# A change to a kernel

A Trainium2 kernel in Tile for eight cores. Each change is traced through the code before it is run; then its result is given, and at the end why.

## The inputs

From the reference program:

~~~python
kernel_name = 'mk_adaln_d1_jaxref_r8_401119'
_drawn_inputs = setup_float32
def setup_float32(seed: int=0):
    np.random.seed(seed)
    _w = jnp.asarray
    def _L0_attn_setup():
        import jax, jax.numpy as jnp
        import numpy as np
        B, SQ, H = (2, 256, 256)
        NH = 16
        HN = H // NH
        key = jax.random.key(0)
        ks = jax.random.split(key, 6)
        query = jax.random.normal(ks[0], (B, SQ, H), dtype=jnp.float32)
        k_in = jax.random.normal(ks[1], (B, SQ, H), dtype=jnp.float32)
        v_in = jax.random.normal(ks[2], (B, SQ, H), dtype=jnp.float32)
        Wqkv = jax.random.normal(ks[3], (3 * H, H), dtype=jnp.float32) * (1.0 / np.sqrt(H))
        Wproj = jax.random.normal(ks[4], (H, H), dtype=jnp.float32) * (1.0 / np.sqrt(H))
        bproj = jnp.zeros((H,), dtype=jnp.float32)
        return {'query': query, 'key': k_in, 'value': v_in, 'Wqkv': Wqkv, 'Wproj': Wproj, 'bproj': bproj}
    _L0_attn_in = _L0_attn_setup()
    def _L0_ffn_setup():
        import jax, jax.numpy as jnp
        import numpy as np
        TOP_K = 2
        key = jax.random.key(0)
        ks = jax.random.split(key, 4)
        G, S, F, E, H = (4, 256, 256, 8, 256)
        return {'x': jax.random.normal(ks[0], (G, S, F), dtype=jnp.float32), 'router_logits': jax.random.normal(ks[1], (F, E), dtype=jnp.float32) * 0.02, 'gating_einsum': jax.random.normal(ks[2], (E, 2, H, F), dtype=jnp.float32) * 0.02, 'linear': jax.random.normal(ks[3], (E, H, F), dtype=jnp.float32) * 0.02, 'per_expert_scale': jnp.ones((E,), dtype=jnp.float32), 'router_scale': jnp.ones((F,), dtype=jnp.float32)}
    _L0_ffn_in = _L0_ffn_setup()
    _L0_c = _w((lambda *s: np.random.randn(*s).astype(np.float32) * 0.05)(4, 256))
    _L0_wmod = _w((lambda *s: np.random.randn(*s).astype(np.float32) * 0.05)(256, 6 * 256) * 256 ** (-0.5))
    _d = {'L0_attn_query': _L0_attn_in['query'], 'L0_attn_key': _L0_attn_in['key'], 'L0_attn_value': _L0_attn_in['value'], 'L0_attn_Wqkv': _L0_attn_in['Wqkv'], 'L0_attn_Wproj': _L0_attn_in['Wproj'], 'L0_attn_bproj': _L0_attn_in['bproj'], 'L0_ffn_router_logits': _L0_ffn_in['router_logits'], 'L0_ffn_gating_einsum': _L0_ffn_in['gating_einsum'], 'L0_ffn_linear': _L0_ffn_in['linear'], 'L0_ffn_per_expert_scale': _L0_ffn_in['per_expert_scale'], 'L0_ffn_router_scale': _L0_ffn_in['router_scale'], 'L0_c': _L0_c, 'L0_wmod': _L0_wmod}
    _x0 = _d['L0_attn_query']
    _d['L0_attn_query'] = jax.random.normal(jax.random.fold_in(jax.random.key(0), 1), (4, 512, 256), dtype=_x0.dtype)
    del _x0
    return _d
def setup_float32(seed=0):
    import zlib
    import numpy as np
    out = dict(_drawn_inputs(seed))
    spreads = {'L0_attn_bproj': (0.0, 0.326),
     'L0_ffn_per_expert_scale': (1.0, 0.6),
     'L0_ffn_router_scale': (1.0, 0.6)}
    factors = {'L0_ffn_router_logits': 8.0, 'L0_ffn_gating_einsum': 8.0, 'L0_ffn_linear': 8.0}
    for name, (base, spread) in spreads.items():
        noise = np.random.default_rng([zlib.crc32(name.encode()), seed]).standard_normal(out[name].shape)
        drawn = base * np.exp(spread * noise) if base else spread * noise
        out[name] = jnp.asarray(drawn.astype(out[name].dtype))
    for name, factor in factors.items():
        out[name] = (out[name] * factor).astype(out[name].dtype)
    return out
def setup_inputs():
    return {k: jnp.asarray(v).astype(jnp.bfloat16) for k, v in setup_float32(0).items()}
~~~

## The kernel

This version passes the check below. Lines that stand in the diff are not repeated here, as marked.

~~~python
import concourse.bass as bass
import concourse.tile as tile
from concourse import mybir
from concourse.masks import make_identity
from concourse.replica_groups import get_cc_xor_peer_info
BF = mybir.dt.bfloat16
F32 = mybir.dt.float32
U32 = mybir.dt.uint32
# ... lines 9 to 14 stand in the diff
    base = arm.logical - arm.logical % 8
    total = 0
    for r in range(1, 8):
        p = get_cc_xor_peer_info(base + r, r, node_id_4=arm.node_id_4)
        total += bin(p.peer_dma_mask).count("1")
    return total
def kernel(tc, ins, outs):
    nc = tc.nc
    with (
        tc.sbuf_pool(name="sb", bufs=1) as sb,
        tc.sbuf_pool(name="wk", bufs=2) as wk,
        tc.psum_pool(name="psS", bufs=2) as psS,
        tc.psum_pool(name="psT", bufs=2) as psT,
        tc.psum_pool(name="psC", bufs=2) as psC,
        tc.manual_schedule(),
    ):
        _body(tc, nc, ins, outs, sb, wk, psS, psT, psC)
# ... lines 32 to 41 stand in the diff
    c4 = T("c4", [4, 256], BF)
    S.dma_start(out=c4[:], in_=ins["L0_c"][:, :])
    load_x(0)
    wm = T("wm", [128, 2, 1536], BF)
    wmod = ins["L0_wmod"].rearrange("(c p) n -> p c n", p=128)
    xT = T("xT", [128, 4, 2, 512], BF)
    def load_xT(b):
# ... lines 49 to 68 stand in the diff
    load_x(3)
    load_xT(3)
    SY.dma_start(out=wm[:, :, 512:1536], in_=wmod[:, :, 512:1536])
    xo = T("xo", [128, 2, 256], BF)
    SY.dma_start(
        out=xo[:],
        in_=x[bass.ds(bq, 1), bass.ds(half * 256, 256), :].rearrange("o (t p) f -> p (o t) f", p=128),
    )
    wp = T("wp", [128, 2, 256], BF)
    SY.dma_start(out=wp[:], in_=ins["L0_attn_Wproj"].rearrange("(c p) n -> p c n", p=128))
    wg = T("wg", [128, 8, 2, 512], BF)
    wl = T("wl", [128, 8, 2, 256], BF)
    ge = ins["L0_ffn_gating_einsum"].rearrange("e g h f -> e (g h) f")
    for e in range(8):
        SY.dma_start_transpose(out=wg[:, e, :, :], in_=ge[e])
    for j in range(2):
        SY.dma_start(out=wl[:, 4 * j : 4 * j + 4], in_=ins["L0_ffn_linear"][4 * j : 4 * j + 4].rearrange("e (c p) f -> p e c f", p=128))
    ident = T("ident", [128, 128], BF)
    make_identity(nc, ident[:])
    wT = T("wT", [128, 2, 384], BF)
    V.memset(wT[:], 0.0)
    cen = T("cen", [128, 2, 256], BF)
    V.memset(cen[:], -1.0 / 256)
    for c in range(2):
        V.tensor_tensor(cen[:, c, 128 * c : 128 * c + 128], ident[:], cen[:, c, 128 * c : 128 * c + 128], ALU.add)
    Vs = T("Vs", [128, 4, 4, 4, 17], BF)
    V.memset(Vs[:], 1.0)
    ones = T("ones", [128, 128], BF)
    V.memset(ones[:], 1.0)
    eps5 = T("eps5", [128, 1])
    V.memset(eps5[:], 1e-5)
    onesf = T("onesf", [128, 128])
    G.memset(onesf[:], 1.0)
    econst = T("econst", [128, 1])
    G.memset(econst[:], E_)
    mhalf = T("mhalf", [128, 4])
    G.memset(mhalf[:], -0.5)
    iota8 = T("iota8", [128, 8])
    G.iota(iota8[:], [[1, 8]], channel_multiplier=0, allow_small_or_imprecise_dtypes=True)
    bp = T("bp", [128, 2, 1], BF)
    bpb = T("bpb", [128, 256], BF)
    rl = T("rl", [128, 2, 8], BF)
    rs = T("rs", [128, 2, 1], BF)
    pes = T("pes", [128, 8], BF)
    with nc.allow_non_contiguous_dma(reason="tiny vectors"):
        G.dma_start(out=rs[:], in_=ins["L0_ffn_router_scale"].rearrange("(c p o) -> p c o", p=128, o=1))
        G.dma_start(out=rl[:], in_=ins["L0_ffn_router_logits"].rearrange("(c p) e -> p c e", p=128))
# ... lines 116 to 126 stand in the diff
    def stats(b, ts=range(4)):
        for t in ts:
            V.bn_stats(st[b][:, t, :], xs[:, b, t, :])
    def rst(b, act):
        for t in range(4):
            V.bn_aggr(mv[b][:, t, :], st[b][:, t, :])
        if act:
            S.activation(rstd[b][:, :, 0], mv[b][:, :, 1], AF.Ln, bias=eps5[:])
            S.activation(rsb[b][:], rstd[b][:, :, 0], AF.Exp, scale=-0.5)
            S.activation(rstd[b][:, :, 0], rstd[b][:, :, 0], AF.Exp, scale=-0.5)
        else:
            V.tensor_scalar(rstd[b][:, :, 0], mv[b][:, :, 1], 1e-5, None, ALU.add)
# ... lines 139 to 153 stand in the diff
        if eng is S:
            S.copy(Wb[:, b], pwb[:, :, 0:320])
# ... lines 156 to 179 stand in the diff
    pcf = pc[:].rearrange("p c k -> p (c k)")
    S.activation(ec[:], pcf, AF.Exp, scale=-1.0)
    V.tensor_scalar(ec[:], ec[:], 1e30, 1.0, ALU.min, ALU.add)
    V.reciprocal(ec[:], ec[:])
    sc = T("sc", [128, 8])
    V.tensor_tensor(sc[:], ec[:], pcf, ALU.mult)
    schl = T("schl", [128, 2, 2, 4], BF)
    scv = sc[:].rearrange("p (c k) -> p c k", c=2)
    V.tensor_copy(schl[:, :, 0, :], scv)
# ... lines 189 to 195 stand in the diff
    sa = T("modA", [128, 4, 4])
    V.tensor_copy(sa[:], pm[:, :, 4:8])
    V.tensor_tensor(sa[:], sa[:], pm[:, :, 0:4], ALU.add)
    ca1 = T("ca1", [128, 2, 4])
# ... lines 200 to 206 stand in the diff
    for j, k in enumerate((1, 0)):
        S.copy(wT[:, :, 128 * j : 128 * j + 128].rearrange("p c (i d) -> p c i d", i=4)[:, :, :, 0:16], pw[:, k].rearrange("p c (i d) -> p c i d", i=4))
    S.copy(wT[:, :, 256:384].rearrange("p c (j v) -> p c j v", j=2), pw[:, 2].unsqueeze(2).to_broadcast([128, 2, 2, 64]))
# ... lines 210 to 216 stand in the diff
        P.matmul(pqb[:, 4:8], wT[:, c, 256:384], sab[:, c, :], start=(c == 0), stop=(c == 1))
    qb = T("qb", [128, 4])
    vb = T("vb", [128, 2, 1])
    S.copy(qb[:], pqb[:, 0:4])
    for j in range(2):
        S.copy(vb[64 * j : 64 * j + 64, :, 0], pqb[64 * j : 64 * j + 64, 4:8].rearrange("p (c j) -> p c j", j=2)[:, :, j])
    qkv_q(0)
    wmodb(1, S)
    stats(1)
    rst(1, False)
    units = [(0, 0), (0, 1), (1, 0), (1, 1), (2, 0), (3, 0), (2, 1), (3, 1)]
    PTs = {}
    pctx = {}
# ... lines 230 to 237 stand in the diff
                P.matmul(
                    ps[:, h, 128 * kc : 128 * kc + 128],
                    KT[32 * i : 32 * i + 16, b, 128 * kc : 128 * kc + 128],
                    QT[32 * i : 32 * i + 16, b, 128 * qt : 128 * qt + 128],
                    start=True, stop=True,
                )
        S.activation(PTs[k][:, 2 * hp : 2 * hp + 2].rearrange("p h k q -> p h (k q)"), ps[:], AF.Exp, scale=0.25)
# ... lines 245 to 261 stand in the diff
        V.tensor_scalar(tmp, g, 0.0, 0.5, ALU.is_ge, ALU.subtract)
        V.tensor_scalar(o, g, -1.0, None, ALU.mult)
        V.tensor_tensor(o, o, g, ALU.max)
        V.scalar_tensor_tensor(o, o, 0.25, tmp, ALU.max, ALU.mult)
    modB = T("modB", [128, 8, 1])
    ga = T("ga", [128, 2, 1])
    gtmp = T("gtmp", [128, 2, 1])
    cb1 = T("cb1", [128, 2, 1])
    sbm = modB
    gab = T("gab", [128, 256])
    gbb = T("gbb", [128, 256])
    gt1 = T("gt1", [128, 256])
# ... lines 274 to 280 stand in the diff
        V.tensor_copy(modB[:], pm2[:, :, 1:2])
        V.tensor_tensor(modB[:], modB[:], pm2[:, :, 0:1], ALU.add)
        clampsign(ga[:], modB[:, 0:2, :], gtmp[:])
        G.tensor_scalar(cb1[:], modB[:, 4:6, :], 1.0, None, ALU.add)
# ... lines 285 to 291 stand in the diff
                P.matmul(pgb[:], schl[:, c, hl, bass.ds(pbq, 1)].to_broadcast([128, 128]), wm[:, c, col : col + 256], start=(n == 0), stop=(n == 3))
                n += 1
        clampsign(o, pgb[:], gt1[:])
# ... lines 295 to 301 stand in the diff
        V.tensor_tensor(WpT[:, :, 0:256], pwp[:], gab[:].unsqueeze(1).to_broadcast([128, 2, 256]), ALU.mult)
        G.tensor_tensor(bgab[:], bpb[:], gab[:], ALU.mult)
        for t in range(2):
            G.tensor_tensor(xob[:, t], bgab[:], xo[:, t], ALU.add)
    rsl = T("rsl", [128, 2, 1])
    RA = T("RA", [128, 2, 16])
    R0 = T("R0", [128, 2, 8])
    R1 = T("R1", [128, 2, 8])
    R1h = T("R1h", [128, 2, 2, 8], BF)
    R2 = T("R2", [128, 2, 8])
    R2h = T("R2h", [128, 2, 2, 8], BF)
    RB = T("RB", [128, 2, 8])
    prs = T("prs", [128, 16])
    xoT = T("xoT", [128, 2, 256], BF)
    xr = T("xr", [128, 2, 8])
    pesf = T("pesf", [128, 8])
    def prepC():
        G.tensor_scalar(rsl[:], rs[:], 1.0 / 16, None, ALU.mult)
        for c in range(2):
            G.tensor_scalar(R0[:, c], rl[:, c], rsl[:, c], None, ALU.mult)
# ... lines 322 to 328 stand in the diff
        V.scalar_tensor_tensor(R1[:], prs[:, 0:8].unsqueeze(1).to_broadcast([128, 2, 8]), -1.0 / 256, RA[:, :, 0:8], ALU.mult, ALU.add)
        G.tensor_copy(R1h[:, :, 0, :], R1[:])
        G.tensor_tensor(R1h[:, :, 1, :], R1[:], R1h[:, :, 0, :], ALU.subtract)
        for c in range(2):
            G.tensor_scalar(R2[:, c], R1[:, c], ga[:, c], None, ALU.mult)
# ... lines 334 to 346 stand in the diff
                for hl in range(2):
                    P.matmul(prw[:, c, :], wp[:, fc, 128 * c : 128 * c + 128], R2h[:, fc, hl, :], start=(n == 0), stop=(n == 3))
                    n += 1
        for t in range(2):
            for c in range(2):
                P.matmul(prw[:, 2 + t, :], onesf[:], RB[:, c], start=(c == 0), stop=False)
            n = 0
            for c in range(2):
                for hl in range(2):
                    P.matmul(prw[:, 2 + t, :], xoT[:, c, 128 * t : 128 * t + 128], R1h[:, c, hl, :], start=False, stop=(n == 3))
                    n += 1
        V.tensor_copy(WpT[:, :, 256:264], prw[:, 0:2])
        V.tensor_tensor(WpT[:, :, 264:272], prw[:, 0:2], WpT[:, :, 256:264], ALU.subtract)
        V.tensor_copy(xr[:], prw[:, 2:4])
    x2 = T("x2", [128, 2, 256])
    h2T = T("h2T", [128, 2, 2, 128], BF)
# ... lines 363 to 371 stand in the diff
        st2, mv2, ve, r2 = W1("st2", n=6), W1("mv2", n=2), W1("ve"), W1("r2")
        V.bn_stats(st2[:], x2[:, qt])
        V.bn_aggr(mv2[:], st2[:])
        V.tensor_scalar(ve[:], mv2[:, 1:2], 1e-5, None, ALU.add)
        G.tensor_tensor(r2[:], ve[:], mhalf[:, 0:1], ALU.pow)
        lg = W1("lg", n=8)
        V.tensor_tensor(lg[:], py[:, 256:264], xr[:, qt], ALU.add)
# ... lines 379 to 385 stand in the diff
            S.activation(h2T[:, qt, 0, :], pt[:, 0, :], AF.Identity, bias=sbm[:, 2], scale=cb1[:, 0])
        else:
            V.tensor_scalar(h2T[:, qt, 0, :], pt[:, 0, :], cb1[:, 0], sbm[:, 2], ALU.mult, ALU.add)
        V.tensor_scalar(h2T[:, qt, 1, :], pt[:, 1, :], cb1[:, 1], sbm[:, 3], ALU.mult, ALU.add)
        ch[qt] = (lg, r2)
    def chain_b(qt):
        lg, r2 = ch[qt]
        V.scalar_tensor_tensor(lg[:], lg[:], r2[:], prs[:, 8:16], ALU.mult, ALU.add)
        m8, i8, i8f = W1("m8", n=8), W1("i8", U32, 8), W1("i8f", n=2)
        hsq = W1("hsq", BF, 256)
# ... lines 396 to 402 stand in the diff
        ms, rr, dl, ee, w1, w2 = W1("ms"), W1("rr"), W1("dl"), W1("ee"), W1("w1"), W1("w2")
        V.tensor_scalar(ms[:], pss[:, 0:1], 1.0 / 256, 1e-6, ALU.mult, ALU.add)
        G.tensor_tensor(rr[:], ms[:], mhalf[:, 0:1], ALU.pow)
        A, B = W1("A", n=8), W1("B", n=8)
        V.scalar_tensor_tensor(A[:], iota8[:], i8f[:, 0:1], pesf[:], ALU.is_equal, ALU.mult)
        V.scalar_tensor_tensor(B[:], iota8[:], i8f[:, 1:2], pesf[:], ALU.is_equal, ALU.mult)
        ch[qt] = (m8, rr, dl, ee, w1, w2, A, B)
    def chain_c(qt):
        m8, rr, dl, ee, w1, w2, A, B = ch[qt]
        V.tensor_scalar(dl[:], m8[:, 1:2], m8[:, 0:1], rr[:], ALU.subtract, ALU.mult)
        G.tensor_tensor(ee[:], econst[:], dl[:], ALU.pow)
    def chain_d(qt):
        m8, rr, dl, ee, w1, w2, A, B = ch[qt]
        V.tensor_scalar(w1[:], ee[:], 1.0, None, ALU.add)
        V.reciprocal(w1[:], w1[:])
        V.tensor_tensor(w2[:], w1[:], ee[:], ALU.mult)
        V.tensor_scalar(A[:], A[:], w1[:], None, ALU.mult)
# ... lines 420 to 448 stand in the diff
            for c in range(2):
                k = ep * 4 + e1 * 2 + c
                P.matmul(pas[qt][:], a2[:, e1, c, :], wl[:, 2 * ep + e1, c, :], start=(k == 0), stop=(k == 15))
    def fin(qt):
        yo = W1("yo", n=256)
        V.scalar_tensor_tensor(yo[:], pas[qt][:], 2.0, gbb[:], ALU.mult, ALU.mult)
# ... lines 455 to 460 stand in the diff
            for arm in tc.SwitchCoreId([mybir.EngineType.Pool], n=128):
# ... lines 462 to 473 stand in the diff
    score(0, 0)
    score(0, 1)
    bc(1)
    score(1, 0)
    qkv_k(1)
    qkv_q(1)
    score(1, 1)
    pv(0)
    wmodb(2, V)
    stats(2)
    rst(2, False)
    score(2, 0)
    pv(1)
    bc(2)
    score(2, 1)
    qkv_k(2)
    qkv_q(2)
    wmodb(3, V)
    stats(3)
    rst(3, False)
    score(3, 0)
    prepA()
    pv(2)
    score(3, 1)
    bc(3)
    score(4, 0)
    pv(3)
    qkv_k(3)
    qkv_q(3)
    score(4, 1)
    gate_bc(gab[:], 512)
    G.tensor_scalar(gab[:], gab[:], 2.0, None, ALU.mult)
    prepB()
    score(5, 0)
    pv(4)
    prepC()
    score(5, 1)
    ctxfin(0, 0)
    prepD()
    score(6, 0)
    pv(5)
    ctxfin(0, 1)
    score(6, 1)
    chain_a(0, False)
    gate_bc(gbb[:], 1280)
    score(7, 0)
    pv(6)
    ctxfin(1, 0)
    for q in range(2):
# ... lines 523 to 529 stand in the diff
    chain_c(0)
    gate(0, 1)
    chain_a(1, True)
    chain_d(0)
    lin(0, 0)
    gate(0, 2)
    lin(0, 1)
    chain_b(1)
    gate(0, 3)
    chain_c(1)
    lin(0, 2)
    lin(0, 3)
    gate(1, 0)
    fin(0)
    chain_d(1)
    send(0)
    gate(1, 1)
    lin(1, 0)
    gate(1, 2)
    lin(1, 1)
    gate(1, 3)
    lin(1, 2)
# ... lines 552 to 554 stand in the diff
~~~

## The check

Each version is built for the chip and then run in the instruction-level simulator with its race detector on. The run must end, and the outputs must be finite and agree with the reference within bounds. A version can fail by a data race, a semaphore race, a deadlock, NaN or inf, wrong values, a read of memory that it has not written, or a refusal by the build. The simulator fills memory that was never written with NaN and refuses most reads of bytes that still belong to an earlier tile. Tile gives a tile its slot at its first write; tiles of one tag take their slots in the order in which the code first writes them, while other ready work may be reordered; a deadlock over slots is found when the kernel is built. The race detector takes semaphore waits and drains, with what follows from them, as order. Queue order serves between TensorE's matmuls and transposes, except in the row-tile case below; on another engine it does not order a compute instruction's write after an earlier compute instruction's read, whatever the distance. It also counts as data races, when nothing orders them, two engines on one PSUM bank and 32-partition quadrant, reads included; two matmuls from different row tiles of one tiling mode into one bank and quadrant; and two Pool instructions in which different Q7 cores both read or both write the same 16 partitions, the cores being counted from each operand's start partition. A wait on an engine's compute instruction covers its earlier compute instructions. Most reads of SBUF or PSUM bytes last written under another tensor's name are refused, padding included.

## Change 1, to the kernel above

~~~diff
--- before.py
+++ after.py
@@ -9,6 +9,181 @@
 ALU = mybir.AluOpType
 AF = mybir.ActivationFunctionType
 E_ = 2.718281828459045
+class _Op:
+    __slots__ = ("eng", "fn", "dur", "lat", "reads", "writes", "dma", "preds", "succs", "level", "idx", "start", "end")
+class _Plan:
+    def __init__(self):
+        self.ops, self.tags, self.of_tile = [], {}, {}
+    def tile(self, pool, shape, dt, name, tag=None, bufs=2, own=False):
+        kw = {"tag": tag} if tag else {}
+        if own:
+            kw["bufs"] = bufs
+        t = pool.tile(shape, dt, name=name, **kw)
+        lst = self.tags.setdefault((id(pool), tag or name), [])
+        lst.append(t[:].name)
+        self.of_tile[t[:].name] = (lst, len(lst) - 1, bufs)
+        return t
+    @staticmethod
+    def region(a):
+        dims = list(a.ap)
+        pstride, pn = dims[0]
+        if not isinstance(a.offset, int):
+            return (a.name, 0, 128, 0, 1 << 30)
+        p0 = a.offset // pstride if pstride else 0
+        f0 = a.offset - p0 * pstride
+        span = sum(s * (n - 1) for s, n in dims[1:]) + 1
+        esz = 4 if a.dtype in (F32, U32) else 2
+        return (a.name, p0, p0 + pn, f0 * esz, (f0 + span) * esz)
+    @staticmethod
+    def hit(x, y):
+        return x[0] == y[0] and x[1] < y[2] and y[1] < x[2] and x[3] < y[4] and y[3] < x[4]
+    def add(self, eng, fn, dur, lat, reads, writes, dma=None):
+        o = _Op()
+        o.eng, o.fn, o.dur, o.lat, o.dma = eng, fn, dur, lat, dma
+        o.reads, o.writes = reads, writes
+        o.preds, o.succs, o.idx = {}, [], len(self.ops)
+        self.ops.append(o)
+        return o
+    def engine(self, nc_eng, name):
+        plan = self
+        class E:
+            def __getattr__(self, m):
+                def call(*a, **k):
+                    plan.record(nc_eng, name, m, a, k)
+                return call
+        return E()
+    def record(self, nc_eng, eng, m, a, k):
+        aps = [v for v in list(a) + list(k.values()) if hasattr(v, "ap") and hasattr(v, "offset")]
+        out = k["out"] if "out" in k else a[0]
+        ins_ = [v for v in aps if v is not out]
+        onchip = [v for v in ins_ if str(v.space).find("DRAM") < 0]
+        writes = [self.region(out)] if str(out.space).find("DRAM") < 0 else []
+        reads = [self.region(v) for v in onchip]
+        if m == "matmul" and not k.get("start", True):
+            reads += writes
+        n = 1
+        for d in out.shape[1:]:
+            n *= d
+        psum = any("PS" in str(v.space).upper() for v in aps)
+        f32 = any(v.dtype in (F32, U32) for v in aps if v.shape[1:] and v.shape[-1] > 1)
+        nptr = sum(1 for v in ins_ if v.free_size() == 1)
+        dma = None
+        if "dma" in m:
+            size = n * out.shape[0] * 2
+            dma = max(size / 345e3, 0.02) if "transpose" not in m else size / 292e3
+            dur, lat = 0.45, 0.9
+            if eng == "Pool":
+                dur = 0.6
+        elif eng == "PE":
+            cols = n
+            kk = ins_[0].shape[0]
+            dur = max(cols / 2.0e3, 0.03)
+            if kk <= 32 and m == "matmul":
+                dur *= 0.5
+            if ins_[0].dtype == F32:
+                dur *= 4
+            lat = 0.26
+        elif eng == "ACT":
+            dur, lat = (61 + n if psum else 112 + n) / 1.2e3 + 0.09 * nptr, 0.28
+            if m == "preload_act_table_set":
+                dur = 1.283
+        elif eng == "DVE":
+            if m == "reciprocal":
+                cyc = 62 + 6.2 * n
+            elif psum or f32 or "scalar_tensor" in m or m.startswith("bn"):
+                cyc = 64 + n
+            elif m in ("tensor_scalar", "tensor_copy", "memset"):
+                cyc = 66 + n / 4
+            else:
+                cyc = 66 + n / 2
+            if m == "bn_stats":
+                cyc = 66 + ins_[0].free_size()
+            dur, lat = cyc / 960 + 0.04 * nptr, 0.2
+        else:
+            if k.get("op", a[-1] if a else None) == ALU.pow:
+                dur = 0.37 + 0.137 * n
+            elif m == "memset":
+                dur = n / 1180
+            elif m == "tensor_scalar":
+                dur = 0.1 + n * 0.0028 + 0.09 * nptr
+            else:
+                dur = 0.12 + n * 0.0021
+            lat = 0.2
+        self.add(eng, lambda: getattr(nc_eng, m)(*a, **k), dur, lat, reads, writes, dma)
+    def build(self):
+        last_w, touched = {}, {}
+        for o in self.ops:
+            names = {r[0] for r in o.reads + o.writes}
+            for nme in names:
+                info = self.of_tile.get(nme)
+                if info and nme not in touched:
+                    lst, j, bufs = info
+                    if j >= bufs:
+                        for q in touched.get(lst[j - bufs], []):
+                            o.preds[q.idx] = min(o.preds.get(q.idx, 9), q.lat)
+            for kind, regs in (("r", o.reads), ("w", o.writes)):
+                for r in regs:
+                    for q in touched.get(r[0], []):
+                        if q is o:
+                            continue
+                        raw = any(self.hit(r, w) for w in q.writes)
+                        war = kind == "w" and any(self.hit(r, w) for w in q.reads)
+                        if raw or war:
+                            o.preds[q.idx] = max(o.preds.get(q.idx, 0), q.lat if raw else 0.08)
+            for nme in names:
+                touched.setdefault(nme, []).append(o)
+        for o in self.ops:
+            for i, l in list(o.preds.items()):
+                q = self.ops[i]
+                if q.eng == o.eng and q.dma is None:
+                    o.preds[i] = 0.0 if o.eng == "PE" else min(l, 0.09)
+                q.succs.append(o)
+        for o in reversed(self.ops):
+            o.level = o.dur + (o.dma or 0) + max((o_s.level + o_s.preds[o.idx] for o_s in o.succs), default=0.0)
+    def issue(self, strict=()):
+        self.build()
+        free, dma_free = {}, 0.0
+        todo = list(self.ops)
+        npred = {o.idx: len(o.preds) for o in todo}
+        ready = [o for o in todo if not npred[o.idx]]
+        est = {o.idx: 0.0 for o in ready}
+        ptr = {e: [o for o in todo if o.eng == e] for e in strict}
+        order = []
+        while ready:
+            best = None
+            engs = {}
+            for o in ready:
+                if o.eng in ptr and ptr[o.eng][0] is not o:
+                    continue
+                engs.setdefault(o.eng, []).append(o)
+            for e, lst in engs.items():
+                f = free.get(e, 0.0)
+                t = max(f, min(est[o.idx] for o in lst))
+                cand = max((o for o in lst if est[o.idx] <= t + 0.03), key=lambda o: (o.level, -o.idx))
+                s = max(f, est[cand.idx])
+                if best is None or s < best[0]:
+                    best = (s, cand)
+            s, o = best
+            ready.remove(o)
+            if o.eng in ptr:
+                ptr[o.eng].pop(0)
+            o.start = s
+            free[o.eng] = s + o.dur
+            o.end = s + o.dur
+            if o.dma is not None:
+                b = max(o.end + 0.65, dma_free)
+                dma_free = b + o.dma
+                o.end = dma_free
+            order.append(o)
+            for q in o.succs:
+                est[q.idx] = max(est.get(q.idx, 0.0), o.end + q.preds[o.idx])
+                npred[q.idx] -= 1
+                if not npred[q.idx]:
+                    ready.append(q)
+        assert len(order) == len(self.ops)
+        for o in order:
+            o.fn()
+        return order
 def input_shard_spec():
     return {}
 def _peer_total(arm):
@@ -32,10 +207,15 @@
 def _body(tc, nc, ins, outs, sb, wk, psS, psT, psC):
     out = outs[0]
     x = ins["L0_attn_query"]
-    V, S, P, G, SY = nc.vector, nc.scalar, nc.tensor, nc.gpsimd, nc.sync
+    plan = _Plan()
+    V, S, P, G, SY = (plan.engine(e, n) for e, n in ((nc.vector, "DVE"), (nc.scalar, "ACT"), (nc.tensor, "PE"), (nc.gpsimd, "Pool"), (nc.sync, "SP")))
+    nc.scalar.preload_act_table_set("natural_log_exp_and_others")
+    apid = nc.scalar.partition_id()
+    pid = nc.sync.partition_id()
+    ppid = nc.tensor.partition_id()
+    vpid = nc.vector.partition_id()
     def T(name, shape, dt=F32):
         return sb.tile(shape, dt, name=name)
-    S.preload_act_table_set("natural_log_exp_and_others")
     xs = T("xs", [128, 4, 4, 256], BF)
     def load_x(b):
         SY.dma_start(out=xs[:, b], in_=x[b].rearrange("(t p) f -> p t f", p=128))
@@ -49,20 +229,16 @@
         SY.dma_start_transpose(out=xT[:, b], in_=x[b])
     wq = T("wq", [64, 3, 256], BF)
     wqv = ins["L0_attn_Wqkv"].rearrange("(i b c d) f -> b i d c f", i=4, b=4, c=3, d=16)
-    apid = S.partition_id()
     for i in range(4):
         S.dma_start(out=wq[16 * i : 16 * i + 16], in_=wqv[bass.ds(apid // 2, 1), i].rearrange("o d c f -> (o d) c f"))
     SY.dma_start(out=wm[:, :, 0:512], in_=wmod[:, :, 0:512])
     load_xT(0)
     load_x(1)
     load_xT(1)
-    pid = SY.partition_id()
     bq = pid // 2
     half = pid % 2
-    ppid = P.partition_id()
     poff = (ppid % 2) * 256
     pbq = ppid // 2
-    vpid = V.partition_id()
     voff = (vpid % 2) * 256
     load_x(2)
     load_xT(2)
@@ -116,11 +292,11 @@
         G.dma_start(out=bp[:], in_=ins["L0_attn_bproj"].rearrange("(c p o) -> p c o", p=128, o=1))
         G.dma_start(out=bpb[:], in_=ins["L0_attn_bproj"][:].partition_broadcast(128))
         G.dma_start(out=pes[:], in_=ins["L0_ffn_per_expert_scale"][:].partition_broadcast(128))
-    st = [wk.tile([128, 4, 6], F32, name="st", bufs=4) for _ in range(4)]
-    mv = [wk.tile([128, 4, 2], F32, name="mv", bufs=4) for _ in range(4)]
-    rstd = [wk.tile([128, 4, 1], F32, name="rstd", bufs=4) for _ in range(4)]
-    rsb = [wk.tile([128, 4], BF, name="rsb", bufs=4) for _ in range(4)]
-    rbc = [wk.tile([128, 512], BF, name="rbc", bufs=4) for _ in range(4)]
+    st = [plan.tile(wk, [128, 4, 6], F32, "st", bufs=4, own=True) for _ in range(4)]
+    mv = [plan.tile(wk, [128, 4, 2], F32, "mv", bufs=4, own=True) for _ in range(4)]
+    rstd = [plan.tile(wk, [128, 4, 1], F32, "rstd", bufs=4, own=True) for _ in range(4)]
+    rsb = [plan.tile(wk, [128, 4], BF, "rsb", bufs=4, own=True) for _ in range(4)]
+    rbc = [plan.tile(wk, [128, 512], BF, "rbc", bufs=4, own=True) for _ in range(4)]
     Wb = T("Wb", [128, 4, 2, 320], BF)
     KT = T("KT", [128, 4, 512], BF)
     QT = T("QT", [128, 4, 256], BF)
@@ -139,15 +315,15 @@
             G.tensor_tensor(rstd[b][:, :, 0], rstd[b][:, :, 0], mhalf[:], ALU.pow)
             G.tensor_copy(rsb[b][:], rstd[b][:, :, 0])
     def bc(b):
-        pb = psT.tile([128, 512], BF, name="prb", tag="T")
+        pb = plan.tile(psT, [128, 512], BF, "prb", "T")
         for t in range(4):
             P.transpose(pb[:, 128 * t : 128 * t + 128], rsb[b][:, t : t + 1].to_broadcast([128, 128]), ident[:])
         V.tensor_copy(rbc[b][:], pb[:])
     def wmodb(b, eng):
-        cab = wk.tile([128, 2, 256], BF, name="cab")
+        cab = plan.tile(wk, [128, 2, 256], BF, "cab")
         for c in range(2):
             V.tensor_scalar(cab[:, c], cen[:, c], ca1[:, c, b : b + 1], None, ALU.mult)
-        pwb = psS.tile([128, 2, 512], F32, name="pwb", tag="S")
+        pwb = plan.tile(psS, [128, 2, 512], F32, "pwb", "S")
         for m in range(2):
             for c in range(2):
                 P.matmul(pwb[:, m, 0:320], cab[:, c, 128 * m : 128 * m + 128], wT[:, c, 0:320], start=(c == 0), stop=(c == 1))
@@ -156,24 +332,24 @@
         else:
             V.tensor_copy(Wb[:, b], pwb[:, :, 0:320])
     def qkv_k(b):
-        pk = psT.tile([128, 512], F32, name="pk", tag="T")
+        pk = plan.tile(psT, [128, 512], F32, "pk", "T")
         for c in range(2):
             P.matmul(pk[:], Wb[:, b, c, 0:128], xT[:, b, c, :], start=(c == 0), stop=(c == 1))
         V.tensor_tensor(KT[:, b, :], pk[:], rbc[b][:], ALU.mult)
     def qkv_q(b):
-        pq = psT.tile([128, 512], F32, name="pq", tag="T")
+        pq = plan.tile(psT, [128, 512], F32, "pq", "T")
         for c in range(2):
             P.matmul(pq[:, 0:256], Wb[:, b, c, 128:256], xT[:, b, c, bass.ds(poff, 256)], start=(c == 0), stop=(c == 1))
         for t in range(4):
             for c in range(2):
                 P.matmul(pq[:, 256 + 64 * t : 320 + 64 * t], xT[:, b, c, 128 * t : 128 * t + 128], Wb[:, b, c, 256:320], start=(c == 0), stop=(c == 1))
-        q0 = wk.tile([128, 256], BF, name="q0")
+        q0 = plan.tile(wk, [128, 256], BF, "q0")
         V.tensor_tensor(q0[:], pq[:, 0:256], rbc[b][:, bass.ds(voff, 256)], ALU.mult)
         V.tensor_scalar(QT[:, b, :], q0[:], qb[:, b : b + 1], None, ALU.add)
         V.tensor_tensor(Vs[:, b, :, :, 0:16].rearrange("p t i d -> p t i d"), pq[:, 256:512].rearrange("p (t i d) -> p t i d", t=4, i=4),
                         rstd[b][:].unsqueeze(3).to_broadcast([128, 4, 4, 16]), ALU.mult)
     stats(0, [0, 1])
-    pc = psT.tile([128, 2, 4], BF, name="pc", tag="T")
+    pc = plan.tile(psT, [128, 2, 4], BF, "pc", "T")
     for c in range(2):
         P.transpose(pc[:, c, :], c4[:, 128 * c : 128 * c + 128], ident[0:4, 0:4])
     ec = T("ec", [128, 8])
@@ -189,7 +365,7 @@
     V.tensor_tensor(schl[:, :, 1, :], scv, schl[:, :, 0, :], ALU.subtract)
     stats(0, [2, 3])
     rst(0, True)
-    pm = psT.tile([128, 4, 8], F32, name="pm", tag="T")
+    pm = plan.tile(psT, [128, 4, 8], F32, "pm", "T")
     for j in range(4):
         for c in range(2):
             P.matmul(pm[:, j, :], wm[:, c, 128 * j : 128 * j + 128], schl[:, c].rearrange("p h k -> p (h k)"), start=(c == 0), stop=(c == 1))
@@ -200,7 +376,7 @@
     V.tensor_scalar(ca1[:], sa[:, 2:4, :], 1.0, None, ALU.add)
     sab = T("sab", [128, 2, 4], BF)
     G.tensor_copy(sab[:], sa[:, 0:2, :])
-    pw = psC.tile([128, 3, 2, 64], BF, name="pw", tag="C")
+    pw = plan.tile(psC, [128, 3, 2, 64], BF, "pw", "C")
     for k in range(3):
         for c in range(2):
             P.transpose(pw[:, k, c, :], wq[:, k, 128 * c : 128 * c + 128], ident[0:64, 0:64])
@@ -210,7 +386,7 @@
     wmodb(0, S)
     bc(0)
     qkv_k(0)
-    pqb = psC.tile([128, 8], F32, name="pqb", tag="C")
+    pqb = plan.tile(psC, [128, 8], F32, "pqb", "C")
     for c in range(2):
         P.matmul(pqb[:, 0:4], wT[:, c, 128:256], sab[:, c, :], start=(c == 0), stop=(c == 1))
     for c in range(2):
@@ -230,8 +406,8 @@
     def score(k, hp):
         b, qt = units[k]
         if hp == 0:
-            PTs[k] = wk.tile([128, 4, 4, 128], BF, name="PT", bufs=3)
-        ps = psS.tile([128, 2, 512], F32, name="ps", tag="S")
+            PTs[k] = plan.tile(wk, [128, 4, 4, 128], BF, "PT", bufs=3, own=True)
+        ps = plan.tile(psS, [128, 2, 512], F32, "ps", "S")
         for kc in range(4):
             for h in range(2):
                 i = 2 * hp + h
@@ -245,17 +421,17 @@
     def pv(k):
         b, qt = units[k]
         if qt not in pctx:
-            pctx[qt] = psC.tile([128, 16, 17], F32, name="pctx", tag="C")
+            pctx[qt] = plan.tile(psC, [128, 16, 17], F32, "pctx", "C")
         for i in range(4):
             for kc in range(4):
                 P.matmul(pctx[qt][:, 4 * b + i, :], PTs[k][:, i, kc, :], Vs[:, b, kc, i, :], start=(kc == 0), stop=(kc == 3), skip_group_check=True)
     ctxT = T("ctxT", [128, 2, 2, 128], BF)
     def ctxfin(qt, c):
-        rc = wk.tile([128, 8, 1], F32, name="rc")
-        cx = wk.tile([128, 8, 16], BF, name="cx")
+        rc = plan.tile(wk, [128, 8, 1], F32, "rc")
+        cx = plan.tile(wk, [128, 8, 16], BF, "cx")
         V.reciprocal(rc[:], pctx[qt][:, 8 * c : 8 * c + 8, 16:17])
         V.tensor_tensor(cx[:], pctx[qt][:, 8 * c : 8 * c + 8, 0:16], rc[:].to_broadcast([128, 8, 16]), ALU.mult)
-        pct = psT.tile([128, 128], BF, name="pct", tag="T")
+        pct = plan.tile(psT, [128, 128], BF, "pct", "T")
         P.transpose(pct[:], cx[:].rearrange("p n d -> p (n d)"), ident[:])
         V.tensor_scalar(ctxT[:, qt, c, :], pct[:], vb[:, c], None, ALU.add)
     def clampsign(o, g, tmp):
@@ -274,7 +450,7 @@
     bga = T("bga", [128, 2, 1])
     xob = T("xob", [128, 2, 256])
     def prepA():
-        pm2 = psT.tile([128, 8, 2], F32, name="pm2", tag="T")
+        pm2 = plan.tile(psT, [128, 8, 2], F32, "pm2", "T")
         for j in range(8):
             for c in range(2):
                 P.matmul(pm2[:, j, :], wm[:, c, 512 + 128 * j : 640 + 128 * j], schl[:, c, :, bass.ds(pbq, 1)].rearrange("p h k -> p (h k)"), start=(c == 0), stop=(c == 1))
@@ -285,7 +461,7 @@
         G.tensor_scalar(ga[:], ga[:], 2.0, None, ALU.mult)
         G.tensor_tensor(bga[:], bp[:], ga[:], ALU.mult)
     def gate_bc(o, col):
-        pgb = psT.tile([128, 256], F32, name="pgb", tag="T")
+        pgb = plan.tile(psT, [128, 256], F32, "pgb", "T")
         n = 0
         for c in range(2):
             for hl in range(2):
@@ -295,7 +471,7 @@
     WpT = T("WpT", [128, 2, 272], BF)
     bgab = T("bgab", [128, 256])
     def prepB():
-        pwp = psT.tile([128, 2, 256], BF, name="pwp", tag="T")
+        pwp = plan.tile(psT, [128, 2, 256], BF, "pwp", "T")
         for c in range(2):
             for fc in range(2):
                 P.transpose(pwp[:, c, 128 * fc : 128 * fc + 128], wp[:, fc, 128 * c : 128 * c + 128], ident[:])
@@ -322,7 +498,7 @@
             G.tensor_scalar(RA[:, c, 0:8], R0[:, c], cb1[:, c], None, ALU.mult)
             G.tensor_scalar(RA[:, c, 8:16], R0[:, c], sbm[:, 2 + c], None, ALU.mult)
         G.tensor_copy(pesf[:], pes[:])
-        pr = psT.tile([128, 16], F32, name="pr", tag="T")
+        pr = plan.tile(psT, [128, 16], F32, "pr", "T")
         for c in range(2):
             P.matmul(pr[:], onesf[:], RA[:, c], start=(c == 0), stop=(c == 1))
         V.tensor_copy(prs[:], pr[:])
@@ -334,13 +510,13 @@
             G.tensor_scalar(RB[:, c], R1[:, c], bga[:, c], None, ALU.mult)
         G.tensor_copy(R2h[:, :, 0, :], R2[:])
         G.tensor_tensor(R2h[:, :, 1, :], R2[:], R2h[:, :, 0, :], ALU.subtract)
-        pxo = psT.tile([128, 2, 256], BF, name="pxo", tag="T")
+        pxo = plan.tile(psT, [128, 2, 256], BF, "pxo", "T")
         for t in range(2):
             for c in range(2):
                 P.transpose(pxo[:, c, 128 * t : 128 * t + 128], xo[:, t, 128 * c : 128 * c + 128], ident[:])
         V.tensor_copy(xoT[:], pxo[:])
     def prepD():
-        prw = psT.tile([128, 4, 8], F32, name="prw", tag="T")
+        prw = plan.tile(psT, [128, 4, 8], F32, "prw", "T")
         for c in range(2):
             n = 0
             for fc in range(2):
@@ -363,9 +539,9 @@
     wbc = T("wbc", [128, 2, 8, 128], BF)
     ch = {}
     def W1(name, dt=F32, n=1):
-        return wk.tile([128, n], dt, name=name)
+        return plan.tile(wk, [128, n], dt, name)
     def chain_a(qt, act):
-        py = psT.tile([128, 272], F32, name="py", tag="T")
+        py = plan.tile(psT, [128, 272], F32, "py", "T")
         for c in range(2):
             P.matmul(py[:], ctxT[:, qt, c, :], WpT[:, c, :], start=(c == 0), stop=(c == 1))
         V.tensor_tensor(x2[:, qt], py[:, 0:256], xob[:, qt], ALU.add)
@@ -379,7 +555,7 @@
         V.tensor_tensor(lg[:], lg[:], py[:, 264:272], ALU.add)
         xn2 = W1("xn2", BF, 256)
         V.tensor_scalar(xn2[:], x2[:, qt], mv2[:, 0:1], r2[:], ALU.subtract, ALU.mult)
-        pt = psT.tile([128, 2, 128], BF, name="pt2", tag="T")
+        pt = plan.tile(psT, [128, 2, 128], BF, "pt2", "T")
         for c in range(2):
             P.transpose(pt[:, c, :], xn2[:, 128 * c : 128 * c + 128], ident[:])
         if act:
@@ -396,7 +572,7 @@
         V.tensor_tensor(hsq[:], h2T[:, qt].rearrange("p c q -> p (c q)"), h2T[:, qt].rearrange("p c q -> p (c q)"), ALU.mult)
         V.max(m8[:], lg[:])
         V.max_index(i8[:], m8[:], lg[:])
-        pss = psT.tile([128, 2], F32, name="pss", tag="T")
+        pss = plan.tile(psT, [128, 2], F32, "pss", "T")
         for c in range(2):
             P.matmul(pss[:], hsq[:, 128 * c : 128 * c + 128], ones[:, 0:2], start=(c == 0), stop=(c == 1))
         V.tensor_copy(i8f[:], i8[:, 0:2])
@@ -420,29 +596,30 @@
         wt = W1("wt", BF, 8)
         V.scalar_tensor_tensor(wt[:], B[:], w2[:], A[:], ALU.mult, ALU.add)
         for g in range(2):
-            pb = psT.tile([128, 4, 128], F32, name="pb", tag="T")
+            pb = plan.tile(psT, [128, 4, 128], F32, "pb", "T")
             for e in range(4):
                 P.matmul(pb[:, e, :], wt[:, 4 * g + e : 4 * g + e + 1].to_broadcast([128, 128]), ident[:], start=True, stop=True)
             S.copy(wbc[:, qt, 4 * g : 4 * g + 4, :], pb[:])
     mine = [T(f"mine{q}", [128, 256], BF) for q in range(2)]
     pas, gls, a1s, a2s, pgs = {}, {}, {}, {}, {}
     def gate(qt, ep):
-        pg = psS.tile([128, 2, 512], F32, name="pg", tag="S")
+        pg = plan.tile(psS, [128, 2, 512], F32, "pg", "S")
         for e1 in range(2):
             e = 2 * ep + e1
             for m in range(4):
                 for c in range(2):
                     P.matmul(pg[:, e1, 128 * m : 128 * m + 128], wg[:, e, c, 128 * m : 128 * m + 128], h2T[:, qt, c, :], start=(c == 0), stop=(c == 1))
-        gl = wk.tile([128, 2, 256], BF, name="gl", bufs=4)
+        gl = plan.tile(wk, [128, 2, 256], BF, "gl", bufs=4, own=True)
         S.activation(gl[:], pg[:, :, 0:256], AF.Gelu_apprx_tanh)
-        a1 = wk.tile([128, 2, 2, 128], BF, name="a1", bufs=4)
+        plan.ops[-1].reads.append(("table", 0, 1, 0, 1))
+        a1 = plan.tile(wk, [128, 2, 2, 128], BF, "a1", bufs=4, own=True)
         V.tensor_tensor(a1[:].rearrange("p e c q -> p e (c q)"), gl[:], pg[:, :, 256:512], ALU.mult)
         a1s[qt, ep] = a1
     def lin(qt, ep):
         if ep == 0:
-            pas[qt] = psC.tile([128, 256], F32, name="pa", tag="C")
+            pas[qt] = plan.tile(psC, [128, 256], F32, "pa", "C")
         a1 = a1s[qt, ep]
-        a2 = wk.tile([128, 2, 2, 128], BF, name="a2", bufs=4)
+        a2 = plan.tile(wk, [128, 2, 2, 128], BF, "a2", bufs=4, own=True)
         for e1 in range(2):
             V.tensor_tensor(a2[:, e1], a1[:, e1], wbc[:, qt, 2 * ep + e1 : 2 * ep + e1 + 1, :].to_broadcast([128, 2, 128]), ALU.mult)
         for e1 in range(2):
@@ -455,6 +632,8 @@
         V.tensor_tensor(mine[qt][:], yo[:], x2[:, qt], ALU.add)
     every = [T(f"every{q}", [128, 8, 256], BF) for q in range(2)]
     def send(qt):
+        plan.add("Pool", lambda: send_now(qt), 1.5, 5.0, [plan.region(mine[qt][:]), plan.region(every[qt][:])], [])
+    def send_now(qt):
         ev = every[qt]
         with tc.collective(replica_groups=[list(range(8))], shared_outs=[ev[:]], sems=1, stream=f"s{qt}") as cc:
             (recv,) = cc.sems
@@ -462,12 +641,12 @@
                 rank = arm.logical % 8
                 if rank == 0:
                     cc.wait_entry_barrier(synchronizes=[ev[:]])
-                    G.tensor_copy(ev[:, 0, :], mine[qt][:])
+                    nc.gpsimd.tensor_copy(ev[:, 0, :], mine[qt][:])
                     cc.wait_inc(recv, _peer_total(arm), acquire=[ev[:]])
                 else:
                     p = get_cc_xor_peer_info(arm.logical, rank, node_id_4=arm.node_id_4)
                     cc.remote_dma(ev[:, rank, :], mine[qt][:], remote_sem=recv, pid=p.peer_pid, routing_id=p.peer_routing_id, dma_engine_mask=p.peer_dma_mask)
-        SY.dma_start(
+        nc.sync.dma_start(
             out=out.rearrange("b (s t p) f -> t p (b s) f", p=128, t=2)[qt],
             in_=ev[:],
         )
@@ -523,7 +702,8 @@
         G.memset(every[q][:], 0.0)
     score(7, 1)
     chain_b(0)
-    S.preload_act_table_set("gelu_apprx_tanh_and_others")
+    exps = [plan.region(t[:]) for t in PTs.values()]
+    plan.add("ACT", lambda: nc.scalar.preload_act_table_set("gelu_apprx_tanh_and_others"), 1.283, 0.0, exps, [("table", 0, 1, 0, 1)])
     gate(0, 0)
     pv(7)
     ctxfin(1, 1)
@@ -552,3 +732,4 @@
     lin(1, 3)
     fin(1)
     send(1)
+    plan.issue(strict=("SP",))
~~~

### Trace

1. The hunks, in the order of the diff.
   - `_Op`/`_Plan`: a Python recorder. `tile` keeps a list per tag, `region` makes byte boxes, `record` stores closures and costs, `build` makes edges, and `issue` list-schedules and then calls the closures.
   - `_body`: V, S, P, G and SY become recorders. The first table preload and the partition ids are emitted directly.
   - `st`, `mv`, `rstd`, `rsb`, `rbc`: now `plan.tile`, bufs 4.
   - `prb`, `pk`, `pq`, `pc`, `pm`, `pm2`, `pgb`, `pwp`, `pr`, `pxo`, `pct`, `prw`, `py`, `pt2`, `pss`, `pb`: tag "T" through `plan.tile`. `pwb`, `ps`, `pg`: tag "S". `pw`, `pqb`, `pctx`, `pa`: tag "C".
   - `gate`: the Gelu gets a pseudo-region "table". The second preload writes it and reads the PT regions.
   - `send`: one opaque Pool op that calls `send_now`.
   - End: `plan.issue(strict=("SP",))`.

2. What order reaches the builder? `issue` ends with `for o in order: o.fn()`, so every instruction is emitted in planned order under `tc.manual_schedule()`. Only SP keeps its recorded order, through `ptr`. PE, DVE, ACT and Pool may be permuted wherever `preds` allows. Tile still makes semaphores for the order it receives, so an omitted data edge would change values, and an omitted slot edge would change which tile takes a slot first.

3. Data edges. For each region, `build` compares with every earlier toucher of the same name: `raw` tests the earlier writes (covering read-after-write and write-after-write), and `war` tests earlier reads against a write. Matmuls with `start=False` add their output to `reads`. A dynamic offset returns the whole tensor. `ident` is written by `make_identity(nc, ...)` directly, ahead of all planned ops, so its readers need no edge. Data order is covered.

4. Second table load. `exps` reads all PT tiles, so the preload is a write after every... A correction: "table" is its only write, and `exps` sits in `reads`, so the edges come from the Exp writes of PT by `raw`. All score Exps therefore precede it. The Gelus read "table" and follow it. Earlier Ln and Exp ops feed the scores through `rsb` and `Wb`. This order holds.

5. `send`. Its reads are `mine[qt]` and `every[qt]`, so it follows `fin` and the `G.memset` of `every`. Inside, `nc.gpsimd` and `nc.sync` are the real engines. The two sends use different streams and tiles. No conflict is seen in the printed lines.

6. `allow_non_contiguous_dma` now closes before the deferred `G.dma_start` closures run. Does that refuse the build? The sources of `rs` and `bp` end in `o=1`, `rl` ends in 8 contiguous elements, and the broadcasts are contiguous. The Trainium skill does not say when the builder would reject these, so this stays open and carries little weight.

7. Slot edges. In `build`:
   `if info and nme not in touched:` ... `if j >= bufs: for q in touched.get(lst[j - bufs], [])`.
   After each op, `touched.setdefault(nme, []).append(o)` runs. So only the first recorded op of a tile gets edges from the tile `bufs` places earlier. Does a later op of the same tile inherit them? Only if its region overlaps the first op's, through `hit`, or other edges lead back to that op or to those users.

8. Test on `pxo` ([128,2,256] BF). The first transpose, t=0, c=0, writes bytes 0–256. The second, t=0, c=1, writes `pxo[:, 1, 0:128]`, bytes 512–768. The third writes 256–512 and the fourth 768–1024. No pair hits. Ops 2 to 4 read `xo` and `ident`, so their only predecessor is the `xo` DMA. `pwp` is alike: the four transposes write disjoint 256-byte pieces, and ops 2 to 4 depend only on the `wp` DMA.

9. The T list in recorded order: pc 0, pm 1, prb 2, pk 3, pq 4, prb 5, pk 6, pq 7, prb 8, pk 9, pq 10, pm2 11, prb 12, pk 13, pq 14, pgb 15, pwp 16, pr 17, pxo 18. `psT` has `bufs=2`. `pgb`'s first matmul waits for the users of pk 13, and its later matmuls have `start=False`, hence follow it.

10. When does the planner place the loose transposes? SP transfers up to `wp`, by its own rates: four `xs` at 0.76 us, four `xT` at 0.9, `wm` about 2.3, `xo` and `wp` 0.38 each. That is about 9.7 us, and some 12 us with issue and latency. When may pk 13 finish? DVE must first do 16 `bn_stats` at (66+256)/960 = 0.34 us, 5.4 us in all. Each batch adds `rbc` 0.6, `Wb` about 0.73 (batches 1 to 3 off ACT), `KT` 0.6, `q0` 0.33, `QT` and `Vs` about 0.5, and `cab` about 0.3, so near 3 us. The sum up to the `KT` of batch 3 is well past 15 us.

11. Does PE hold these ops back? `issue` takes the smallest start time over the engines and idles PE with a ready op for at most 0.03 us. `level` decides only between candidates within 0.03 us. A score set costs 8 × 0.032 us on PE against about 0.9 us for its Exp, so PE has idle gaps. Around 12 us, therefore, `pxo` ops 2–4 and `pwp` ops 2–4 are emitted, while pk 13 and pgb 15 have yet to be first written.

12. Consequence in slots. `pwp` and `pxo` take T slots at these first writes. `pwp` frees its slot only after `V.tensor_tensor(WpT..., pwp[:], gab...)`. `gab` needs `pgb`, a T tile, which waits for pk 13, another T tile. `pxo` frees its slot only after `V.tensor_copy(xoT...)`, which needs `pxo` op 1, edged on `pwp`'s users. Both slots are thus held by tiles whose release lies later in the emission than the first write of pk 13. PE is one queue in that order: pk 13's matmul waits for a slot, and the transposes and `pgb` matmuls that would free it stand behind. This is a cycle.

13. Other places with the same gap: `prb` (four transposes at 256-byte steps), `pm2` (eight regions), and `pwb` and `pg` on tag "S". These add chances of an earlier cycle; none removes the one above.

14. Ranking. The slot cycle follows from the planner's fixed order, not from run timing, and a slot deadlock is found at build. The deferred DMA permission of step 6 is a weaker possibility of a refusal. Values and races are not reached. The forecast is a deadlock over the T slots while the kernel is built.

Verdict before the run: it deadlocks (chance of passing: 9 in 100).

### Result

The version deadlocked.

~~~text
concourse.bass_interp.DeadlockException: Deadlock detected!
Tile prb_238 (needed by I-487, InstMatmult from kernel.py::112) is waiting for a slot of tag 'T' of pool 'psT' (bufs=2); all of that tag's slots are held by pm_175, prb_225.
If the tiles on a line above must be live at the same time, raise bufs= for their tag or give some of them another tag.
Core 0, ins I-488, InstMatmult from kernel.py::112 deadlocked waiting for instruction I-487, InstMatmult from kernel.py::112 to start in instruction I-488
Core 0, ins I-490, InstMatmult from kernel.py::112 deadlocked waiting for instruction I-488, InstMatmult from kernel.py::112 to start in instruction I-490
Core 0, ins I-494, InstMatmult from kernel.py::112 deadlocked waiting for instruction I-493, InstMatmult from kernels/tile_own_9
~~~

## Trying a fix

Steps 7 and 13 found it. `prb_238` is batch 2's, `prb_225` batch 1's: loose transposes took a slot beside `pm_175`. Every op needs the slot edges. The same box test frees `pq`'s `start=True` matmuls to clear an open group's written-bits, so TensorE writes per tile need recorded order.

~~~diff
--- before.py
+++ after.py
@@ -117,5 +117,5 @@
             for nme in names:
                 info = self.of_tile.get(nme)
-                if info and nme not in touched:
+                if info:
                     lst, j, bufs = info
                     if j >= bufs:
@@ -129,5 +129,5 @@
                         raw = any(self.hit(r, w) for w in q.writes)
                         war = kind == "w" and any(self.hit(r, w) for w in q.reads)
-                        if raw or war:
+                        if raw or war or (kind == "w" and o.eng == q.eng == "PE"):
                             o.preds[q.idx] = max(o.preds.get(q.idx, 0), q.lat if raw else 0.08)
             for nme in names:
~~~

With slot edges on all ops, no tile is touched before every user of the tile `bufs` places earlier is emitted, so at most `bufs` tiles per tag are live. All edges still run from recorded earlier to later, so the plan has no cycle. The TensorE chain keeps accumulation groups in one bank whole. What remains is a fault in the reordered Pool, DVE or collective work that the deadlock hid; this weighs moderately. Chance of passing: 72 in 100.

The patched version passed the check.

The patched version passed, though not on a chip, so the deadlock is gone. The patch cures the fault. No run tested either hunk alone, and none showed the accumulation fault: that rests on the code and the PSUM rule. "Every op needs the slot edges" says more than is proven: the TensorE chain passes the first op's edges on within a PSUM tile. It gives up freely ordered writes in one tile, including disjoint transposes.

## Why change 1 failed

A plan must not put an op that can be a tile's first write ahead of the users of the tile whose slot it needs where those users stand behind it in its queue or depend on it or on work behind it. Before the change the recorded order, in which the kernel passed, was the emitted one, and that protected these lines. It also kept each accumulation group together: a `start=True` matmul clears the written-bits of its whole bank in the quadrants it writes, as the Trainium skill's PSUM page states, so byte boxes cannot order groups in one bank.

On a chip. The build stops while the instructions are being ordered, so no program exists and nothing reaches a chip.

The trace in hindsight. Step 7 decided it, and step 13 named `prb`, the tile that actually stuck.

Step 12, "Both slots are thus held by tiles", meaning `pwp` and `pxo`, is false for this run, which stopped with other holders. The later cycle was not run.

Step 3's "Data order is covered" is false: the boxes leave out the written-bits of a bank. In `pq` nothing kept another group's `start=True` matmul from coming between the c=0 and c=1 matmuls of one group.

Step 11, "`level` decides only between candidates within 0.03 us", is false: `est[o.idx] <= t + 0.03` admits every op already ready, however long before.

Step 10's "batches 1 to 3 off ACT" is false: `wmodb(1, S)` copies `Wb` of batch 1 on ACT too, so only batches 2 and 3 put that copy on DVE.

Step 4's route "through `rsb` and `Wb`" leaves out the in-place Exp on `rstd[0]`, but the order holds. That Exp feeds `Vs`, `pv(0)` reads `Vs`, and the one Exp of `score(3, 0)` has slot edges on `pv(0)` because `PT` has `bufs=3`.

The byte ranges of step 8 and the T indices of step 9 recount correctly.

Step 6's doubt is settled: the patched version also defers those `G.dma_start` closures beyond the context, and it builds.

To carry over. When a planner reorders instructions on pooled tiles, check that every op able to be a tile's first write, not just the first recorded one, is ordered after the users of the tile whose slot it takes; pieces with disjoint bytes inherit nothing through a box test. Check too that accumulation groups sharing a PSUM bank and a 32-partition quadrant stay whole.
